# A change to a kernel

A Trainium2 kernel in Tile for eight cores. Each change is traced through the code before it is run; then its result is given, and at the end why.

## The inputs

From the reference program:

~~~python
kernel_name = 'mk_macaron_d2_jaxref_r8_441be5'
~~~

The reference program's inputs, by name, type and shape, before any split over the cores:

~~~text
L0_attn_x: bfloat16 [8, 512, 128]
L0_attn_qkv_weight: bfloat16 [384, 128]
L0_attn_qkv_weight_mask: bfloat16 [384, 128]
L0_attn_out_weight: bfloat16 [128, 128]
L0_attn_out_weight_mask: bfloat16 [128, 128]
L0_attn_out_bias: bfloat16 [128]
L0_attn_out_bias_mask: bfloat16 [128]
L0_ffn_W_base: bfloat16 [128, 128]
L0_ffn_b_base: bfloat16 [128]
L0_ffn_Wd1: bfloat16 [8, 128, 32]
L0_ffn_bd1: bfloat16 [8, 32]
L0_ffn_Wd2: bfloat16 [8, 32, 128]
L0_ffn_bd2: bfloat16 [8, 128]
L0_ffn_Wa_down: bfloat16 [8, 128, 64]
L0_ffn_ba_down: bfloat16 [8, 64]
L0_ffn_Wa_up: bfloat16 [8, 64, 128]
L0_ffn_ba_up: bfloat16 [8, 128]
L1_attn_conv_kernel: bfloat16 [3, 1, 128]
L1_attn_A_log: bfloat16 [128, 16]
L1_attn_W_bc: bfloat16 [128, 32]
L1_attn_b_bc: bfloat16 [32]
L1_attn_Dcoeff: bfloat16 [128]
L1_attn_W_dt: bfloat16 [128, 64]
L1_attn_b_dt: bfloat16 [64]
L1_attn_W_dtp: bfloat16 [64, 128]
L1_attn_b_dtp: bfloat16 [128]
L1_ffn_gate_w: bfloat16 [128, 8]
L1_ffn_bias: bfloat16 [8]
L1_ffn_up_w: bfloat16 [8, 128, 512]
L1_ffn_up_b: bfloat16 [8, 512]
L1_ffn_down_w: bfloat16 [8, 512, 128]
L1_ffn_down_b: bfloat16 [8, 128]
L1_ffn_sw_up: bfloat16 [128, 512]
L1_ffn_sb_up: bfloat16 [512]
L1_ffn_sw_down: bfloat16 [512, 128]
L1_ffn_sb_down: bfloat16 [128]
~~~

## The kernel

This version passes the check below. Parts that the changes do not touch are left out, as marked.

~~~python
from contextlib import ExitStack
import numpy as np
import ml_dtypes
import concourse.bass as bass
from concourse import mybir
F32 = mybir.dt.float32
BF = mybir.dt.bfloat16
I32 = mybir.dt.int32
U32 = mybir.dt.uint32
A = mybir.AluOpType
AF = mybir.ActivationFunctionType
X = mybir.AxisListType.X
# ... lines 13 to 37 left out
def kernel(tc, ins, outs):
    nc = tc.nc
    V, S, G, T, SY = nc.vector, nc.scalar, nc.gpsimd, nc.tensor, nc.sync
# ... lines 41 to 45 left out
    with (
        tc.sbuf_pool(name="cp", bufs=1) as cp,
        tc.sbuf_pool(name="wp", bufs=2) as wp,
        tc.sbuf_pool(name="w1", bufs=1) as w1,
        ExitStack() as outer,
    ):
        P = {}
        def psum(stack, tag, nbig, nacc, nsmall):
            P["big"] = stack.enter_context(tc.psum_pool(name="pb" + tag, bufs=nbig))
            P["acc"] = stack.enter_context(tc.psum_pool(name="pa" + tag, bufs=nacc))
            P["small"] = stack.enter_context(tc.psum_pool(name="ps" + tag, bufs=nsmall))
        def big(dt=F32):
            return P["big"].tile([128, 1024], dt, name="big")
        def accum(shape=(128, 512), dt=F32):
            return P["acc"].tile(list(shape), dt, name="accum")
        def small(shape=(128, 512), dt=F32):
            return P["small"].tile(list(shape), dt, name="small")
# ... lines 63 to 100 left out
        hb = cp.tile([128, 128], BF, name="hb")
        SY.dma_start(out=hb[:], in_=ins[L0F + "b_base"][:].partition_broadcast(128))
# ... lines 103 to 150 left out
        onesf = cp.tile([128, 1], F32, name="onesf")
        V.memset(onesf[:], 1.0)
# ... lines 153 to 155 left out
        xa = [cp.tile([128, 2, 128], F32, name=f"xa{h}") for h in range(2)]
        xc = [cp.tile([128, 2, 128], F32, name=f"xc{h}") for h in range(2)]
        def vecprep(vr, name):
            pv = small((128, 32), BF)
# ... lines 160 to 166 left out
        Ghi = cp.tile([128, 2, 128], BF, name="Ghi")
        Glo = cp.tile([128, 2, 128], BF, name="Glo")
        cbl = cp.tile([128, 2], F32, name="cbl")
        b2 = cp.tile([128, 8], F32, name="b2")
        sq = cp.tile([128, 8], F32, name="sq")
        nlen = cp.tile([128, 1], F32, name="nlen")
        V.memset(nlen[:], -512.0)
        gm = cp.tile([128, 2, 128], F32, name="gm")
        bb = cp.tile([128, 8], BF, name="bb")
        cbm = cp.tile([128, 2, 4], F32, name="cbm")
        def warm(n):
            if n > 0:
                pt = big()
                for _ in range(n):
                    T.matmul(pt[:, 0:512].rearrange("p (a c) -> p a c", a=4), lhsT=wz[:], rhs=wz[:].unsqueeze(1).to_broadcast([128, 4, 128]), start=True, stop=True)
        def prep_g():
            pw = small((128, 256), BF)
            for g in range(2):
                T.transpose(pw[:, g * 128:(g + 1) * 128], Wd2[:, g, :], ident)
            pwv = pw[:].rearrange("p (g c) -> p g c", g=2)
            V.tensor_copy(out=W2T[:], in_=pwv)
            V.tensor_scalar(out=W2n[:], in0=W2T[:], scalar1=-2.0, scalar2=None, op0=A.mult)
            return None
        def prep_gg():
            pg = big()
            for g in range(2):
                T.matmul(pg[:, g * 128:(g + 1) * 128], lhsT=W2T[:, g, :], rhs=W2T[:, g, :], start=(g == 0), stop=(g == 1), skip_group_check=True)
            return pg
# ... lines 195 to 201 stand in the diff
            for g in range(2):
                T.matmul(pb[:, g * 4:g * 4 + 4], lhsT=W2T[:, g, :], rhs=bb[:, 4 * g:4 * g + 4], start=(g == 0), stop=(g == 1), skip_group_check=True)
            V.tensor_scalar(out=b2[:], in0=P["bd2c"], scalar1=2.0, scalar2=None, op0=A.mult)
            V.tensor_tensor(out=sq[:], in0=P["bd2c"], in1=P["bd2c"], op=A.mult)
            V.scalar_tensor_tensor(out=cbm[:], in0=pb[:].rearrange("p (g c) -> p g c", g=2), scalar=2.0,
                                   in1=esum.unsqueeze(1).to_broadcast([128, 2, 4]), op0=A.mult, op1=A.mult)
# ... lines 208 to 210 left out
        def prep_bt():
            pw = big(BF)
            for c in range(4):
                T.transpose(pw[:, c * 128:(c + 1) * 128], gwt[:, c, :], ident)
            S.copy(out=WT[:].rearrange("p c o -> p (c o)"), in_=pw[:, 0:512])
        def prep_b():
            for c in range(4):
                V.scalar_tensor_tensor(out=gwt[:, c, :], in0=wqm[:, c, :], scalar=0.0, in1=wq[:, c, :], op0=A.is_gt, op1=A.mult)
            V.scalar_tensor_tensor(out=ob[:, 0, :], in0=ob[:, 1, :], scalar=0.0, in1=ob[:, 0, :], op0=A.is_gt, op1=A.mult)
# ... lines 220 to 226 left out
        def prep_c():
            G.memset(wpad[:], 0.0)
            G.memset(wpad[:, :, 8:9], 1.0)
            V.tensor_tensor(out=gw[:], in0=gw[:], in1=gwr[:], op=A.subtract)
            V.tensor_copy(out=gw[0:1, :], in_=gb[:])
        def prep_up(es):
            for e in es:
                V.tensor_tensor(out=upw[:, e, :], in0=upw[:, e, :], in1=r0[:, e, :], op=A.subtract)
                G.tensor_copy(out=upw[0:1, e, :], in_=r0[0:1, e, :])
# ... lines 236 to 246 left out
        def prep_rep():
            bbc = P["bbc"]
            prp = small((128, 2))
# ... lines 250 to 252 left out
        def prep_dt():
            pw2 = small((128, 128), BF)
# ... lines 255 to 258 left out
        def prep_wc():
            wdtT, bdt, vb = P["wdtT"], P["bdt"], P["vb"]
            pw3 = small((128, 132))
# ... lines 262 to 264 left out
            V.tensor_tensor(out=bc[:], in0=vb[:, 3:4], in1=pw3[:, 128:129], op=A.add)
        def prep_sel():
            G.tensor_copy(out=wrep[:], in_=wbc[:].rearrange("p (a n) -> p a n", a=2).unsqueeze(3).to_broadcast([128, 2, 16, 8]))
# ... lines 268 to 270 left out
            for g in range(16):
                G.tensor_tensor(out=asel[:, g, :, :], in0=esel[:, g, :].rearrange("p (n d) -> p n d", d=8),
                                in1=nega[:].unsqueeze(2).to_broadcast([128, 16, 8]), op=A.mult)
        H = (slice(0, 256), slice(256, 512))
        ACTE, PEE, DVEE = mybir.EngineType.Activation, mybir.EngineType.PE, mybir.EngineType.DVE
        xn1 = [cp.tile([128, 2, 128], BF, name=f"xn1{h}") for h in range(2)]
        for t_ in xn1:
            G.memset(t_[:, :, 0:1], 1.0)
        def layernorm(src, one=None, act=False, between=None):
            mv, rs = ln_stats(src, act)
            if between is not None:
                between()
            return ln_apply(src, mv, rs, one)
        def ln_stats(src, act=False):
            st = wp.tile([128, 2, 6], F32, name="st")
            mv = wp.tile([128, 2, 2], F32, name="mv")
            ve = wp.tile([128, 2], F32, name="ve")
            rs = wp.tile([128, 2], F32, name="rs")
            for t in range(2):
                V.bn_stats(out=st[:, t, :], in_=src[:, t, :])
            for t in range(2):
                V.bn_aggr(out=mv[:, t, :], in_=st[:, t, :])
            if act:
                S.activation(out=ve[:], in_=mv[:, :, 1], func=AF.Ln, bias=epsc[:])
                S.activation(out=rs[:], in_=ve[:], func=AF.Exp, scale=-0.5)
            else:
                G.tensor_scalar(out=ve[:], in0=mv[:, :, 1], scalar1=EPS, scalar2=None, op0=A.add)
                G.tensor_tensor(out=rs[:], in0=ve[:], in1=nhalf[:, 0:2], op=A.pow)
            return mv, rs
        def ln_apply(src, mv, rs, one=None):
            xn = wp.tile([128, 2, 128], BF, name="xn") if one is None else xn1[one]
            lo = 0 if one is None else 1
            for t in range(2):
                V.tensor_scalar(out=xn[:, t, lo:128], in0=src[:, t, lo:128], scalar1=mv[:, t, 0:1], scalar2=rs[:, t:t + 1],
                                op0=A.subtract, op1=A.mult)
            return xn
        def xpose(xn, wide=False):
            p = big(BF) if wide else small((128, 256), BF)
            for t in range(2):
                T.transpose(p[:, t * 128:(t + 1) * 128], xn[:, t, :], ident)
            return p[:, 0:256]
        def bias_add(x, b):
            G.tensor_tensor(out=x[:], in0=x[:], in1=b.unsqueeze(1).to_broadcast([128, 2, 128]), op=A.add)
        class L0:
# ... lines 315 to 320 left out
            def norm(self, h, lnsrc=None, act=True):
                xn = layernorm(self.x[h] if lnsrc is None else lnsrc, act=act)
                bias_add(self.x[h], hb[:])
                return xn
            def hidden(self, h, xn, wide=True):
                xT = self.xT[h]
                p = xpose(xn, wide)
                V.tensor_scalar(out=xT[:], in0=p, scalar1=1.0, scalar2=0.0, op0=A.mult, op1=A.add, accum_out=self.sx[h][:])
            def hidden_mm(self, h, act=True, wide=True):
                if act == 2:
                    p = big()
                    ph = [p[:, 0:256], p[:, 512:768]]
                else:
                    ph = [big()[:, 0:256] if wide else small((128, 256))[:] for g in range(2)]
                for g in range(2):
                    if g == 0 or wide:
                        T.matmul(ph[g], lhsT=Wd1[:, 4 * g:4 * g + 4, :].rearrange("p e h -> p (e h)"), rhs=self.xT[h][:], start=True, stop=True)
                for g in range(2):
                    if g == 1 and not wide:
                        T.matmul(ph[g], lhsT=Wd1[:, 4 * g:4 * g + 4, :].rearrange("p e h -> p (e h)"), rhs=self.xT[h][:], start=True, stop=True)
                    if act == 2 or (act and g == 0):
                        S.activation(out=self.hT[h][g][:], in_=ph[g], func=AF.Relu, bias=P["bd1c"][:, g:g + 1])
                    else:
# ... lines 344 to 350 stand in the diff
                T.matmul(pr[:, sl], lhsT=W2n[:, g, :], rhs=xT[:], start=True, stop=False)
                T.matmul(pr[:, sl], lhsT=Ghi[:, g, :], rhs=hT[:], start=False, stop=False)
                T.matmul(pr[:, sl], lhsT=Glo[:, g, :], rhs=hT[:], start=False, stop=True)
                junk = wp.tile([128, 256], BF, name="junk")
                V.scalar_tensor_tensor(out=junk[:], in0=pr[:, sl], scalar=cbl[:, g:g + 1], in1=hT[:], op0=A.add, op1=A.mult,
                                       accum_out=self.ls[h][:, g:g + 1])
            def front(self, h, lnsrc=None, act=True):
                xn = self.norm(h, lnsrc, act)
                self.hidden(h, xn)
                self.hidden_mm(h, act)
                self.loss(h)
            def tail(self, after=lambda h: None, wait=lambda: None, fill=0, late=lambda: None):
                pl = accum((1, 8))
                T.matmul(pl[:], lhsT=nlen[:], rhs=sq[:], start=True, stop=False, skip_group_check=True)
                for h in range(2):
                    T.matmul(pl[:], lhsT=self.sx[h][:], rhs=b2[:], start=False, stop=False, skip_group_check=True)
                    for g in range(2):
                        T.matmul(pl[:, 4 * g:4 * g + 4], lhsT=self.ls[h][:, g:g + 1], rhs=nesum, start=False, stop=(h == 1 and g == 1), skip_group_check=True)
                mx = wp.tile([1, 8], F32, name="mx")
                ix = wp.tile([1, 8], U32, name="ix")
                V.max_with_indices(out_max=mx[:], out_indices=ix[:], in_=pl[:])
                wauf = Wau[:].rearrange("p e o -> p (e o)")
                wadf = Wad[:].rearrange("p e r -> p (e r)")
                pos = []
                for h in range(2):
                    po = big()
                    for t in range(2):
                        sl = slice(t * 128, (t + 1) * 128)
                        T.matmul(po[:, sl], lhsT=self.xT[h][:, sl], rhs=Wbase[:], start=(t == 0), stop=False, skip_group_check=True)
                    pos.append(po)
                wait()
                idx = nc.values_load(ix[0:1, 0:1], engines=[PEE, ACTE], min_val=0, max_val=7, skip_runtime_bounds_check_because="max_index over eight values is in 0..7")
                pa = small((64, 512))
                for h in range(2):
                    T.matmul(pa[:, H[h]], lhsT=wadf[:, bass.ds(idx * 64, 64)], rhs=self.xT[h][:], start=True, stop=True)
                warm(fill)
                for h in range(2):
                    S.activation(out=aT[0:64, H[h]], in_=pa[:, H[h]], func=AF.Relu, bias=P["bac"][:, bass.ds(idx, 1)])
                for h in range(2):
                    for t in range(2):
                        sl = slice(t * 128, (t + 1) * 128)
                        T.matmul(pos[h][:, sl], lhsT=aT[0:65, h * 256 + t * 128:h * 256 + t * 128 + 128], rhs=wauf[0:65, bass.ds(idx * 128, 128)],
                                 start=False, stop=(t == 1), skip_group_check=True)
                late()
                for h in range(2):
                    for t in range(2):
                        V.scalar_tensor_tensor(out=self.dst[h][:, t, :], in0=pos[h][:, t * 128:(t + 1) * 128], scalar=0.5, in1=self.x[h][:, t, :],
                                               op0=A.mult, op1=A.add)
                    after(h)
# ... lines 400 to 402 left out
        G.memset(kz[:], 0.0)
        va = cp.tile([128, 4, 16, 9], BF, name="va")
        ot = cp.tile([128, 4, 128], BF, name="ot")
        okc = cp.tile([128, 2], F32, name="okc")
# ... lines 407 to 415 left out
        def at_xT(h, xn, wide):
            bias_add(xa[h], ob[:, 0, :])
            p = xpose(xn, wide)
            xT = wp.tile([128, 256], BF, name="axT")
            V.tensor_copy(out=xT[:], in_=p)
            return xT
        def at_exp(hooks):
            steps = [(ih, jp, m, gp) for ih in range(2) for jp in range(2) for m in range(4) for gp in range(2)]
            n = len(steps) // 2
            def qk(i):
                ih, jp, m, gp = steps[i]
                pst = big()
# ... lines 428 to 435 left out
            for i, (ih, jp, m, gp) in enumerate(steps):
                if i % n == 0:
                    po = accum((128, 2, 144))
                pe = wp.tile([128, 2, 2, 256], BF, name="pe", bufs=3)
                S.activation(out=pe[:].rearrange("p u j i -> p (u j i)"), in_=psts[i][:], func=AF.Exp, scale=SCALE)
                if i + 3 < len(steps):
                    psts.append(qk(i + 3))
# ... lines 443 to 453 left out
        def at_norm(k, po):
            pv4 = po[:].rearrange("p b (h c) -> p b h c", c=9)
            den = pv4[:, :, :, 8]
            rc = wp.tile([128, 2, 16], F32, name="rc")
# ... lines 458 to 461 left out
            ge = wp.tile([128, 2, 16], F32, name="ge")
            V.tensor_scalar(out=ge[:], in0=den, scalar1=DEN_LO, scalar2=None, op0=A.is_ge)
            ok = wp.tile([128, 2, 16], F32, name="ok")
            V.scalar_tensor_tensor(out=ok[:], in0=den, scalar=DEN_HI, in1=ge[:], op0=A.is_le, op1=A.mult, accum_out=okc[:, k:k + 1])
        def at_flip(k, wide=True):
            p = xpose(ot[:, 2 * k:2 * k + 2, :], wide)
            oT = wp.tile([128, 256], BF, name="oT")
            V.tensor_copy(out=oT[:], in_=p)
            return oT
        def at_proj(k, oT):
            pp = small((128, 256))
            for t in range(2):
                sl = slice(t * 128, (t + 1) * 128)
                T.matmul(pp[:, sl], lhsT=oT[:, sl], rhs=WT[:, 3, :], start=True, stop=True)
            for t in range(2):
                V.tensor_tensor(out=xc[k][:, t, :], in0=pp[:, t * 128:(t + 1) * 128], in1=xa[k][:, t, :], op=A.add)
        def at_true_max():
            qa = w1.tile([128, 512], BF, name="qa")
            V.tensor_tensor(out=qa[:], in0=qm[:, 0, :], in1=qm[:, 1, :], op=A.add)
            V.tensor_tensor(out=qa[:], in0=qa[:], in1=qm[:, 2, :], op=A.add)
            V.tensor_tensor(out=qa[:], in0=qa[:], in1=qm[:, 3, :], op=A.add)
            with tc.For_i(0, 16) as h:
                qz = w1.tile([128, 512], BF, name="qz")
                V.tensor_scalar(out=qz[:], in0=qa[:], scalar1=hmask[:, bass.ds(h, 1)], scalar2=None, op0=A.mult)
                for ib in range(4):
                    s2 = big()
                    T.matmul(s2[:, 0:512], lhsT=qz[:, ib * 128:(ib + 1) * 128], rhs=kT[:], start=True, stop=True)
                    nm = wp.tile([128, 1], F32, name="nm")
                    V.reduce_max(out=nm[:], in_=s2[:, 0:512], axis=X)
                    V.tensor_scalar(out=nm[:], in0=nm[:], scalar1=-SCALE, scalar2=None, op0=A.mult)
                    p2 = wp.tile([128, 512], BF, name="p2")
                    dn = wp.tile([128, 1], F32, name="dn")
                    S.activation(out=p2[:], in_=s2[:, 0:512], func=AF.Exp, bias=nm[:], scale=SCALE, accum_out=dn[:])
                    pt = small((128, 512), BF)
                    for jb in range(4):
                        T.transpose(pt[:, jb * 128:(jb + 1) * 128], p2[:, jb * 128:(jb + 1) * 128], ident)
                    p2t = wp.tile([128, 512], BF, name="p2t")
                    V.tensor_copy(out=p2t[:], in_=pt[:])
                    o2 = small((128, 8))
# ... lines 501 to 503 left out
                    V.reciprocal(out=dn[:], in_=dn[:])
                    V.tensor_scalar(out=ot[:, ib, bass.ds(h * 8, 8)], in0=o2[:], scalar1=dn[:], scalar2=None, op0=A.mult)
        upf = upw[:].rearrange("p e i -> p (e i)")
        dnf = dnw[:].rearrange("p e i -> p (e i)")
        class MoE:
# ... lines 509 to 516 left out
            def flip(self, h, xn):
                p = xpose(xn)
                V.tensor_copy(out=self.xT[h][:], in_=p)
            def clear(self):
                for a in self.acc:
                    G.memset(a[:], 0.0)
# ... lines 523 to 527 left out
            def gate_mm(self, h):
                pz = small((128, 2, 8))
# ... lines 530 to 532 left out
            def score(self, pz):
                sg = wp.tile([128, 2, 8], F32, name="sg")
                S.activation(out=sg[:], in_=pz[:], func=AF.Tanh, scale=0.5)
                return sg
            def mask(self, h, pz):
                m8 = wp.tile([128, 2, 8], F32, name="m8")
# ... lines 539 to 543 left out
            def weigh_ops(self, h, sg):
                wv = self.wv[h]
                sm = wp.tile([128, 2], F32, name="sm")
                return [
                    lambda: V.scalar_tensor_tensor(out=wv[:], in0=sg[:], scalar=1.0, in1=self.mk[h][:], op0=A.add, op1=A.mult),
                    lambda: V.reduce_sum(out=sm[:], in_=wv[:], axis=X),
                    lambda: V.tensor_scalar(out=sm[:], in0=sm[:], scalar1=2e-6, scalar2=None, op0=A.add),
                    lambda: V.reciprocal(out=sm[:], in_=sm[:]),
                    lambda: (V.tensor_tensor(out=wv[:], in0=wv[:], in1=sm[:].unsqueeze(2).to_broadcast([128, 2, 8]), op=A.mult),
                             G.tensor_copy(out=wpad[:, 2 * h:2 * h + 2, 0:8], in_=wv[:])),
                ]
            def tokens(self, halves):
                pcn = small((1, 8))
                n = len(halves) * 2
                for i, (h, t) in enumerate((h, t) for h in halves for t in range(2)):
                    T.matmul(pcn[:], lhsT=onesf[:], rhs=self.mk[h][:, t, :], start=(i == 0), stop=(i == n - 1))
# ... lines 560 to 563 left out
            def rank_ops(self, pcn, prior=None):
# ... lines 565 to 567 left out
                both = wp.tile([1, 16], F32, name="both")
                pk = w1.tile([1, 1], F32, name="pkf")
                pki = w1.tile([1, 1], I32, name="pki")
                self.key, self.kx, self.ix, self.pk = key, kx, ix, pki
                def keys():
                    if prior is None:
                        V.tensor_tensor(out=key[:], in0=pcn[:], in1=order, op=A.add)
                    else:
                        V.scalar_tensor_tensor(out=key[:], in0=prior[:], scalar=2.0 ** -10, in1=pcn[:], op0=A.mult, op1=A.add)
# ... lines 577 to 589 left out
            def up(self, e, h, amid=None):
                shared = isinstance(e, int)
                h2 = wp.tile([128, 4, 256], BF, name="h2s", bufs=2) if shared else wp.tile([128, 4, 256], BF, name="h2", bufs=4)
                pu = big()
                for c in range(4):
                    T.matmul(pu[:, c * 256:(c + 1) * 256], lhsT=upf[:, c * 128:c * 128 + 8 * 512 + 128][:, bass.ds(e * 512, 128)],
                             rhs=self.xT[h][:], start=True, stop=True)
                    if c == 1 and amid is not None:
                        amid()
                S.activation(out=h2[:].rearrange("p c i -> p (c i)"), in_=pu[:], func=AF.Gelu)
                return h2
            def down(self, e, h2, pd, first=True):
                for t in range(2):
                    sl = slice(t * 128, (t + 1) * 128)
                    for c in range(4):
                        T.matmul(pd[:, sl], lhsT=h2[:, c, sl], rhs=dnf[:, c * 128:c * 128 + 8 * 512 + 128][:, bass.ds(e * 512, 128)],
                                 start=(first and c == 0 and t == 0), stop=(c == 3), skip_group_check=True)
            def shared_up(self, h):
                return self.up(8, h)
            def shared_bias(self, h):
                pw = small((128, 256), BF)
                for t in range(2):
                    T.transpose(pw[:, t * 128:(t + 1) * 128], wpad[:, 2 * h + t, :], ident)
                wT = wp.tile([128, 256], BF, name="wT")
                V.tensor_copy(out=wT[:], in_=pw[:])
                return wT
            def shared_end(self, h, pd, wT, init=True):
                for t in range(2):
                    sl = slice(t * 128, (t + 1) * 128)
                    T.matmul(pd[:, sl], lhsT=wT[:, sl], rhs=dnb[:], start=False, stop=True, skip_group_check=True)
                acc = self.acc[h][:].rearrange("p t d -> p (t d)")
                if init:
                    V.tensor_copy(out=acc, in_=pd[:])
                else:
                    V.tensor_tensor(out=acc, in0=pd[:], in1=acc, op=A.add)
            def index(self, k):
                return nc.values_load(self.ix[0:1, k:k + 1], engines=[PEE, DVEE], min_val=0, max_val=7,
                                      skip_runtime_bounds_check_because="max_index over eight values is in 0..7")
            def slot(self, e, h, init=False):
                h2 = self.up(e, h)
                pd = accum((128, 256))
                self.down(e, h2, pd)
                return lambda: self.combine(e, h, pd, init)
            def combine(self, e, h, pd, init):
                for f in self.combine_ops(e, h, pd, init):
                    f()
            def combine_ops(self, e, h, pd, init=False):
                return [lambda t=t: self.combine_t(e, h, pd, init, t) for t in range(2)]
            def combine_t(self, e, h, pd, init, t):
# ... lines 639 to 642 left out
                if init:
                    V.tensor_scalar(out=acc[:, t, :], in0=pd[:, sl], scalar1=w, scalar2=None, op0=A.mult)
                else:
                    V.scalar_tensor_tensor(out=acc[:, t, :], in0=pd[:, sl], scalar=w, in1=acc[:, t, :], op0=A.mult, op1=A.add)
            def rest(self, halves, more4, more6, after=lambda: None):
                with tc.If(more4, preferred_fallthrough_block=False):
# ... lines 649 to 657 left out
                    after()
# ... lines 659 to 661 left out
            def final_ops(self, h):
                acc = self.acc[h]
                ma = wp.tile([128, 2], F32, name="ma")
                return [
                    lambda: V.tensor_reduce(out=ma[:], in_=acc[:], axis=X, op=A.max, apply_absolute_value=True),
                    lambda: V.tensor_scalar(out=ma[:], in0=ma[:], scalar1=2.0, scalar2=2e-5, op0=A.mult, op1=A.add),
                    lambda: V.reciprocal(out=ma[:], in_=ma[:]),
                ] + [lambda t=t: V.scalar_tensor_tensor(out=self.dst[h][:, t, :], in0=acc[:, t, :], scalar=ma[:, t:t + 1], in1=self.x[h][:, t, :],
                                                        op0=A.mult, op1=A.add) for t in range(2)]
# ... lines 671 to 678 left out
        be = cp.tile([128, 16, 258], BF, name="be")
        vg = cp.tile([128, 16, 256], BF, name="vg")
        hs0 = cp.tile([128, 16, 258], BF, name="hs0")
        G.memset(al[:, :, 0:2], 0.0)
        G.memset(al[:, :, 257:258], 0.0)
        G.memset(be[:, :, 0:2], 0.0)
        G.memset(be[:, :, 257:258], 0.0)
# ... lines 686 to 688 left out
        def mb_conv(a, b):
            n = b - a
            pc = small()
            for k in range(3):
                T.matmul(pc[:, 0:n], lhsT=cdiag[:, k, :], rhs=xp[:, a + k:b + k], start=(k == 0), stop=(k == 2))
            th = wp.tile([128, 257], F32, name="th")
# ... lines 695 to 698 left out
        def mb_dt(a, b, pc, th):
            n = b - a
            V.tensor_tensor(out=u2[:, a:b], in0=th[:, 0:n], in1=pc[:, 0:n], op=A.mult)
            pd = small()
            T.matmul(pd[:, 0:n], lhsT=Wc[:], rhs=u2[:, a:b], start=True, stop=True)
            et = wp.tile([128, 257], F32, name="et")
            S.activation(out=et[:, 0:n], in_=pd[:, 0:n], func=AF.Exp, bias=bc[:])
            S.activation(out=dt[:, a:b], in_=et[:, 0:n], func=AF.Ln, bias=1.0)
        def mb_bc(a, b):
            n = b - a
            pbc, pcc = accum(), small()
# ... lines 710 to 714 left out
        def mb_v(a, b, pbc):
            V.tensor_tensor(out=v[:, a:b], in0=dt[:, a:b], in1=xp[:, 1 + a:1 + b], op=A.mult)
            V.tensor_scalar(out=Br[:, a:b], in0=pbc[:, 0:b - a], scalar1=bcrep[:, 0:1], scalar2=None, op0=A.add)
        def lhs(w, g):
            return w[:, g, :, :].rearrange("p n d -> p (n d)")
        def mb_alpha(q, c, apart=False):
            n, a = LEN[c], BEG[c]
            b = a + n
            if apart:
                pa, pv = accum()[:], small()[:]
            else:
                pg = big()
                pa, pv = pg[:, 0:512], pg[:, 512:1024]
# ... lines 728 to 737 left out
        def mb_scan(q, c, eng=None):
# ... lines 739 to 741 left out
            else:
                hst = wp.tile([128, 2, 258], BF, name="hs", bufs=3)
                hs = hst[:]
            flat = lambda ap: ap.rearrange("p k l -> p (k l)")
            V.tensor_tensor_scan(out=flat(hs), data0=flat(al[:, 2 * q:2 * q + 2, :]), data1=flat(be[:, 2 * q:2 * q + 2, :]),
                                 initial=0.0, op0=A.mult, op1=A.add)
            (eng or G).tensor_tensor(out=chs[:, 2 * q:2 * q + 2, a:a + n], in0=hs[:, :, 2:2 + n],
                                     in1=Cr[:, a:a + n].unsqueeze(1).to_broadcast([128, 2, n]), op=A.mult)
        def mb_mid_alpha():
            pg = small((128, 32))
            for g in range(16):
                T.matmul(pg[:, g:g + 1], lhsT=lhs(asel, g), rhs=dt[:, 255:256], start=True, stop=True)
            for g in range(16):
                T.matmul(pg[:, 16 + g:17 + g], lhsT=esel[:, g, :], rhs=v[:, 255:256], start=True, stop=True)
            alm = wp.tile([128, 16], F32, name="alm")
            S.activation(out=alm[:], in_=pg[:, 0:16], func=AF.Exp)
            return alm, pg
        def mb_mid(alm, pg):
            bem = wp.tile([128, 16], F32, name="bem")
            h255 = be[:, :, 1]
            return [
                lambda: V.tensor_tensor(out=bem[:], in0=pg[:, 16:32], in1=Br[:, 255:256].to_broadcast([128, 16]), op=A.mult),
                lambda: V.tensor_tensor(out=alm[:], in0=alm[:], in1=hs0[:, :, 256], op=A.mult),
                lambda: V.tensor_tensor(out=h255, in0=alm[:], in1=bem[:], op=A.add),
                lambda: V.tensor_tensor(out=chs[:, :, 255], in0=h255, in1=Cr[:, 255:256].to_broadcast([128, 16]), op=A.mult),
            ]
        def mb_y(h, py, lo=0, hi=16):
# ... lines 769 to 777 left out
        def mb_add(h, py):
            for t in range(2):
                V.tensor_tensor(out=xc[h][:, t, :], in0=py[:, t * 128:(t + 1) * 128], in1=xa[h][:, t, :], op=A.add)
# ... lines 781 to 786 left out
        M = lambda *e: tc.manual_schedule(engines=set(e))
# ... lines 788 to 790 left out
        G.tensor_scalar(out=hb[:], in0=hb[:], scalar1=0.5, scalar2=None, op0=A.mult)
        for h in range(2):
            G.tensor_tensor(out=xa[h][:], in0=xb[:, h, :, :], in1=hb[:].unsqueeze(1).to_broadcast([128, 2, 128]), op=A.add)
        fa, fc = L0(xa, xa), L0(xc, xa)
        fr = []
        with M(ACTE, PEE, DVEE):
            warm(8)
            lns = [ln_stats(xb[:, h, :, :], act=True) for h in range(2)]
            xns = [ln_apply(xb[:, 0, :, :], *lns[0])]
            prep_g()
            warm(1)
            fa.hidden(0, xns[0])
# ... lines 803 to 812 stand in the diff
            fa.loss(0)
            fa.loss(1)
            fa.tail(lambda h: fr.append(ln_stats(xa[h], act=True)), lambda: (prep_b(), warm(2)), 1, prep_bt)
            warm(8)
            xT = at_xT(0, ln_apply(xa[0], *fr[0]), True)
            warm(1)
            pk, pq = big(), big()
            for c, p in ((1, pk), (0, pq)):
                T.matmul(p[:, 0:256], lhsT=WT[:, c, :], rhs=xT[:], start=True, stop=True)
            pk, pq = pk[:, 0:256], pq[:, 0:256]
            at_kz(0, 0, pk, S.copy)
            at_qm(0, 0, pq)
            at_kz(0, 1, pk, S.copy)
            S.copy(out=kT[:, H[0]], in_=pk)
            for g in (2, 3):
                at_kz(0, g, kT[:, H[0]], G.tensor_copy)
            at_qm(0, 1, pq)
            at_v(0, xT, small((128, 256)))
            xn = ln_apply(xa[1], *fr[1])
            at_qm(0, 2, pq)
            at_qm(0, 3, pq)
        def front1a():
            fr.append(at_xT(1, xn, False))
        def front1b():
            pkq = small()
            for c in (1, 0):
                T.matmul(pkq[:, 256 - 256 * c:512 - 256 * c], lhsT=WT[:, c, :], rhs=fr[2][:], start=True, stop=True)
            V.tensor_copy(out=kT[:, H[1]], in_=pkq[:, 0:256])
            for g in range(4):
                at_kz(1, g, kT[:, H[1]], G.tensor_copy)
# ... lines 843 to 845 left out
        with M(ACTE, PEE):
            at_exp({
                -1: front1a,
                0: front1b,
                2: lambda: at_v(1, fr[2], small((128, 256))),
# ... lines 851 to 854 left out
                10: prep_wc,
                11: lambda: prep_up([8, 0, 1, 2, 3]),
                13: lambda: prep_up([4, 5, 6, 7]),
                17: lambda: st8.update(oT=at_flip(0, False)),
                18: lambda: (at_proj(0, st8["oT"]), st8.update(xn=fc.norm(0, act=False))),
                23: lambda: fc.hidden(0, st8["xn"], wide=False),
                24: lambda: fc.hidden_mm(0, act=False, wide=False),
# ... lines 862 to 875 stand in the diff
            for h in range(2):
                at_proj(h, at_flip(h))
            for h in range(2):
                fc.front(h)
        first.close()
        psum(outer, "2", 2, 2, 2)
        xo = [w1.tile([128, 2, 128], BF, name=f"xo{h}") for h in range(2)]
        md, mf = MoE(xa, xa), MoE(xc, xo)
# ... lines 884 to 890 stand in the diff
                md.flip(h, xns[h])
            sgs, pz = [], [md.gate_mm(0)]
            for f in md.mask(0, pz[0]):
                f()
            def second():
                pz.append(md.gate_mm(1))
                for f in md.mask(1, pz[1]):
                    f()
                sgs.append(md.score(pz[0]))
            h2s = [md.up(8, 0, second)]
            sgs.append(md.score(pz[1]))
            md.rank(md.tokens([0, 1]))
            h2s.append(md.up(8, 1))
            pds = small((128, 256))
            md.down(8, h2s[0], pds)
            for h in range(2):
                md.weigh(h, sgs[h])
            val, es = md.leaders(mybir.ALL_ENGINES)
        md.rest((0, 1), val >= 5 * 4096, lambda: val >= 7 * 4096)
        with M(ACTE, PEE, DVEE):
            U = [md.up(e, 0) for e in es]
            p = [accum((128, 256)), accum((128, 256))]
            md.down(es[0], U[0], p[0])
            md.combine(es[0], 0, p[0], False)
            U.append(md.up(es[0], 1))
            md.down(es[1], U[1], p[1])
            wT = md.shared_bias(0)
            md.combine(es[1], 0, p[1], False)
            md.shared_end(0, pds, wT, init=False)
            p.append(accum((128, 256)))
            md.down(es[2], U[2], p[2])
            md.combine(es[2], 0, p[2], False)
            p.append(accum((128, 256)))
            md.down(es[3], U[3], p[3])
            md.combine(es[3], 0, p[3], False)
            U.append(md.up(es[1], 1))
            md.final(0)
            ln0 = ln_stats(xa[0])
            U.append(md.up(es[2], 1))
            p.append(accum((128, 256)))
            md.down(es[0], U[4], p[4])
            md.combine(es[0], 1, p[4], False)
            pds = small((128, 256))
            md.down(8, h2s[1], pds)
            U.append(md.up(es[3], 1))
            wT = md.shared_bias(1)
            xn = ln_apply(xa[0], *ln0)
            px = xpose(xn)
            p.append(accum((128, 256)))
            md.down(es[1], U[5], p[5])
            md.shared_end(1, pds, wT, init=False)
            mb_in(0, px)
            S.preload_act_table_set(EXPLN)
            cv = mb_conv(0, 255)
            md.combine(es[1], 1, p[5], False)
            for k in (2, 3):
                p.append(accum((128, 256)))
                md.down(es[k], U[4 + k], p[4 + k])
                md.combine(es[k], 1, p[4 + k], False)
            mb_dt(0, 255, *cv)
            md.final(1)
            pbc = mb_bc(0, 255)
            mb_v(0, 255, pbc[0])
            mb_alpha(0, 0, True)
            mb_c(0, 255, pbc[1])
            ln1 = ln_stats(xa[1], act=True)
            mb_be(0, 0)
            mb_scan(0, 0)
            mb_alpha(1, 0)
            xn = ln_apply(xa[1], *ln1)
            mb_be(1, 0)
            mb_alpha(2, 0)
            mb_in(1, xpose(xn), True)
# ... lines 964 to 968 left out
        with M(ACTE, DVEE, PEE):
# ... lines 970 to 973 left out
            mb_be(3, 0, G)
# ... lines 975 to 984 left out
            mb_be(6, 0, G)
# ... lines 986 to 1000 left out
            mb_be(2, 1, G)
            mid[3]()
            py = mb_y(0, accum((128, 256)))
# ... lines 1004 to 1006 left out
            mb_be(5, 1, G)
            mb_scan(2, 1)
            mb_add(0, py)
            xn = mf.norm(0, act=True, between=lambda: mb_scan(3, 1))
# ... lines 1011 to 1014 left out
            mf.flip(0, xn)
# ... lines 1016 to 1022 left out
            pd = accum((128, 256))
            mf.down(8, h2, pd)
            weave(mf.rank_ops(pcn, md.key), mf.weigh_ops(0, sg))
            mb_be(7, 1)
            wT = mf.shared_bias(0)
            mb_scan(6, 1)
            mf.shared_end(0, pd, wT)
            mb_scan(7, 1, V)
            py = mb_y(1, small((128, 256)), 0, 12)
            val, es = mf.leaders(mybir.ALL_ENGINES)
        mf.rest((0,), val >= 5 * 4096, lambda: val >= 7 * 4096)
        with M(ACTE, DVEE, PEE):
            h2s = [mf.up(es[0], 0)]
            mb_y(1, py, 12)
            h2s.append(mf.up(es[1], 0))
            h2s.append(mf.up(es[2], 0))
            pdA, pdB = accum(), accum()
            pds = [pd[:, sl] for sl in H for pd in (pdA, pdB)]
            dn = lambda i: mf.down(es[i], h2s[i], pds[i], first=(i < 2))
            cb = [f for i in range(4) for f in mf.combine_ops(es[i], 0, pds[i])]
            dn(0)
            h2s.append(mf.up(es[3], 0))
            mb_add(1, py)
            xn = mf.norm(1)
            cb[0]()
            mf.flip(1, xn)
            cb[1]()
            dn(1)
# ... lines 1051 to 1056 left out
            hu = [mf.up(e, 1) for e in es[:2]]
            dn(2)
            dn(3)
            hu.append(mf.up(8, 1))
            tot = mf.tokens([1])
            pd = [small((128, 256))]
            mf.down(es[0], hu[0], pd[0])
            weave(mf.weigh_ops(1, sg), cb[4:8])
            u4 = w1.tile([1, 1], I32, name="u4")
            u6 = w1.tile([1, 1], I32, name="u6")
            def beyond(u, r):
                uj = wp.tile([1, 8], F32, name="uj")
                V.scalar_tensor_tensor(out=uj[:], in0=mf.key[:], scalar=mf.kx[:, r:r + 1], in1=tot[:], op0=A.is_lt, op1=A.mult, accum_out=u[:])
            hu.append(mf.up(es[2], 1))
            weave(mf.final_ops(0), [lambda: beyond(u4, 3), lambda: beyond(u6, 5)])
            wT = mf.shared_bias(1)
            hu.append(mf.up(es[3], 1))
            pd.append(accum((128, 256)))
            mf.down(es[1], hu[1], pd[1])
            pd.append(accum((128, 256)))
            mf.down(8, hu[2], pd[2])
            mf.combine(es[0], 1, pd[0], True)
            mf.combine(es[1], 1, pd[1], False)
            mf.shared_end(1, pd[2], wT, init=False)
            BC = "counts of at most 1024 picks"
            load = lambda u: nc.values_load(u[0:1, 0:1], min_val=0, max_val=1 << 12, skip_runtime_bounds_check_because=BC)
            pd.append(small((128, 256)))
            mf.down(es[2], hu[3], pd[3])
            mf.combine(es[2], 1, pd[3], False)
            more4 = load(u4)
            pd.append(accum((128, 256)))
            mf.down(es[3], hu[4], pd[4])
            mf.combine(es[3], 1, pd[4], False)
# ... lines 1090 to 1099 left out
~~~

## The check

Each version is built for the chip and then run in the instruction-level simulator with its race detector on. The run must end, and the outputs must be finite and agree with the reference within bounds. A version can fail by a data race, a semaphore race, a deadlock, NaN or inf, wrong values, a read of memory that it has not written, or a refusal by the build. The simulator fills memory that was never written with NaN and refuses most reads of bytes that still belong to an earlier tile. Tile gives a tile its slot at its first write; tiles of one tag take their slots in the order in which the code first writes them, while other ready work may be reordered; a deadlock over slots is found when the kernel is built.

## Change 1, to the kernel above

~~~diff
--- before.py
+++ after.py
@@ -195,7 +195,6 @@
         def prep_h(pg):
             V.tensor_tensor(out=gm[:], in0=pg[:, 0:256].rearrange("p (g c) -> p g c", g=2), in1=blk.unsqueeze(1).to_broadcast([128, 2, 128]), op=A.mult)
             S.copy(out=Ghi[:], in_=gm[:])
-            G.tensor_tensor(out=Glo[:], in0=gm[:], in1=Ghi[:], op=A.subtract)
         def prep_s():
             V.tensor_copy(out=bb[:], in_=P["bd2c"])
             pb = small((128, 8))
@@ -344,7 +343,7 @@
                         V.tensor_scalar(out=self.hT[h][g][:], in0=ph[g], scalar1=P["bd1c"][:, g:g + 1], scalar2=0.0, op0=A.add, op1=A.max)
             def loss(self, h, wide=True):
                 for g in range(2):
-                    self.loss_g(h, g, big() if wide and g == 0 else small())
+                    self.loss_g(h, g, big() if wide and (g == 0 or h == 1) else small())
             def loss_g(self, h, g, pr):
                 xT, hT = self.xT[h], self.hT[h][g]
                 sl = slice(0, 256)
@@ -803,10 +802,11 @@
             pg = prep_gg()
             vec = vecprep(vra, "veca")
             P["bd1c"], P["bd2c"], P["bac"] = vec[:, 0:2], vec[:, 2:10], vec[0:64, 10:18]
+            prep_h(pg)
             fa.hidden_mm(0, 2)
             xns.append(ln_apply(xb[:, 1, :, :], *lns[1]))
-            prep_h(pg)
             fa.hidden(1, xns[1])
+            V.tensor_tensor(out=Glo[:], in0=gm[:], in1=Ghi[:], op=A.subtract)
             prep_s()
             fa.hidden_mm(1, 2)
             warm(1)
@@ -862,14 +862,25 @@
                 26: lambda: fc.loss_g(0, 0, small()),
                 28: lambda: fc.loss_g(0, 1, small()),
             })
-        oT1 = at_flip(1)
-        pok = accum((1, 2))
-        T.matmul(pok[:], lhsT=onesf[:], rhs=okc[:], start=True, stop=True)
-        at_proj(1, oT1)
-        oki = wp.tile([1, 1], I32, name="oki")
-        okj = wp.tile([1, 2], F32, name="okj")
-        V.tensor_scalar(out=okj[:], in0=pok[:], scalar1=1.0, scalar2=0.0, op0=A.mult, op1=A.add, accum_out=oki[:])
-        fc.front(1)
+        with M(ACTE, PEE, DVEE):
+            warm(3)
+            oT1 = at_flip(1)
+            warm(1)
+            at_proj(1, oT1)
+            pok = accum((1, 2))
+            T.matmul(pok[:], lhsT=onesf[:], rhs=okc[:], start=True, stop=True)
+            ln1 = ln_stats(xc[1], act=True)
+            oki = wp.tile([1, 1], I32, name="oki")
+            okj = wp.tile([1, 2], F32, name="okj")
+            V.tensor_scalar(out=okj[:], in0=pok[:], scalar1=1.0, scalar2=0.0, op0=A.mult, op1=A.add, accum_out=oki[:])
+            warm(8)
+            xn = ln_apply(xc[1], *ln1)
+            bias_add(xc[1], hb[:])
+            fc.hidden(1, xn)
+            warm(2)
+            fc.hidden_mm(1)
+            fc.loss(1)
+            warm(2)
         good = nc.values_load(oki[0:1, 0:1], min_val=0, max_val=8192, skip_runtime_bounds_check_because="a count of 8192 flags")
         with tc.If(good < 8192, preferred_fallthrough_block=False):
             at_true_max()
@@ -884,7 +895,7 @@
         md.clear()
         with M(ACTE, PEE, DVEE):
             lns = []
-            fc.tail(lambda h: lns.append(ln_stats(xa[h], act=True)))
+            fc.tail(lambda h: lns.append(ln_stats(xa[h], act=True)), lambda: warm(2), 2, lambda: warm(7))
             xns = [ln_apply(xa[h], *lns[h], one=h) for h in range(2)]
             S.preload_act_table_set(GELU)
             for h in range(2):
~~~

### Trace

1. Hunks in order.
(a) `prep_h`: the GpSimd subtract that fills `Glo` is removed.
(b) `L0.loss`: for h == 1 the g = 1 tile comes from `big()` instead of `small()`.
(c) First block: `prep_h(pg)` moves before `fa.hidden_mm(0, 2)`, and a VectorE subtract into `Glo` is placed after `fa.hidden(1, xns[1])`.
(d) The code after `at_exp` gets a `with M(ACTE, PEE, DVEE):` block, with `fc.front(1)` written out, `ln_stats(..., act=True)` and warm matmuls using tag "big".
(e) `fc.tail` in the second PSUM phase gets `wait = warm(2)`, `fill = 2` and `late = warm(7)`; each takes a `big()` tile.

2. Hunks (a) and (c): who writes `Glo`, and before which read? The writer is `V.tensor_tensor(out=Glo[:], in0=gm[:], in1=Ghi[:], op=A.subtract)`. `gm` is written by VectorE in `prep_h`, and `Ghi` by `S.copy(out=Ghi[:], in_=gm[:])`. Both are traced earlier, so Tile orders the subtract after them. The first reader is `T.matmul(pr[:, sl], lhsT=Glo[:, g, :], ...)` in `fa.loss(0)`, which comes later. Shapes are [128, 2, 128] throughout, with fp32 minus bf16 into bf16. All three operands are in SBUF, which VectorE may read and write. The bytes have a writer before the reader.

3. Could the new engine orders in (c) form a cycle? VectorE reaches the `Glo` subtract after `fa.hidden(1, ...)` and needs ScalarE's copy of `Ghi`. That copy stands in `prep_h`, now ahead of the Relu activations of `hidden_mm(0, 2)`. It needs only `gm`, made from `pg`. The matmuls of `prep_gg` precede it on TensorE. `pg` now ends its life in `prep_h`, before `hidden_mm(0, 2)` asks for its `big()`. That is one live big tile fewer than before, so this place closes.

4. Hunk (b): how many big tiles does `loss(1)` hold? Each `loss_g` writes its tile with three matmuls and reads it with one `scalar_tensor_tensor`. Both reads stand inside their own `loss_g`. The output is 256 fp32 columns starting at column 0, so 1 KiB inside the first of the tile's two banks. A later big tile waits only on earlier reads, so no cycle arises. The `psum` call for the first phase is in lines left out, so its number of slots is not printed. The argument does not need it.

5. Hunk (d): tiles in the new block. `warm(3)` takes a big tile nobody reads, released after its own matmuls. `at_flip(1)` takes a big tile through `xpose(..., wide=True)`, read by the `oT` copy. `warm(1)` takes another. `at_proj` writes a small tile and reads it at once into `xc[1]`. `pok` is an accum tile, read once by the `okj` instruction. `xc[1]` is written before `ln_stats(xc[1], act=True)`. `bias_add(xc[1], hb[:])` comes after `ln_apply` reads it, the same order that `norm` had. No tile here waits on an instruction placed after its own demand. `oki` is still written before `values_load`, and `good` still gates `at_true_max`.

6. Hunk (e): which pool is in force? The lines between are `first.close()`, then `psum(outer, "2", 2, 2, 2)`, then `xo`, `md`, `mf`, `md.clear()` and the block with `fc.tail`. The signature is `psum(stack, tag, nbig, nacc, nsmall)`, so `P["big"]` has `bufs=2`. A [128, 1024] fp32 tile is 4 KiB per partition, two banks. Two of them use 4 banks, and 2 accum plus 2 small use 4 more: 8 of the 8 banks that the Trainium skill's PSUM page gives. There is no spare bank behind these slots.

7. `fc.tail` by hand. `pl` is an accum tile, read by `max_with_indices`. Then the loop `for h in range(2): po = big()` runs:
h = 0: matmuls from `self.xT[0]` write po0, taking big slot 0.
h = 1: matmuls write po1, taking big slot 1.
Both are kept in `pos`. Their last readers are `V.scalar_tensor_tensor(out=self.dst[h][:, t, :], in0=pos[h][...])` at the end of `tail`.

8. Next comes `wait()`, now `warm(2)`: `pt = big()` followed by two matmuls into `pt[:, 0:512]`. This is the third big tile of a two-slot tag. Could it get a slot? The first release is po0's, which needs the two VectorE reads for h = 0. Those reads need the second matmuls `T.matmul(pos[h][:, sl], lhsT=aT[0:65, ...], ..., start=False, ...)`. These in turn need `aT`, which needs `pa`, whose matmuls come after `wait()` in the code.

9. Could TensorE run the later matmuls first and leave `pt` waiting? The block is `with M(ACTE, PEE, DVEE):`, where `M` is `tc.manual_schedule(engines=set(e))`, so TensorE's order in it is the written one. The first matmul into `pt` stands ahead of the `pa` matmuls and the `pos` completions on TensorE. The cycle is: `pt` write waits for release of po0; the release waits for the VectorE read of po0; that read waits for the second po0 matmul; that matmul stands behind the `pt` write on TensorE.

10. Does the same shape in `fa.tail` contradict this? There the hooks `warm(2)`, fill 1 and `prep_bt` also ask for a big tile while two `pos` are live, so the passing code needs at least three big slots in the first phase. `at_exp` keeps scores ahead with `psts.append(qk(i + 3))`, which fits three. The second phase has two, and the old `fc.tail` call passed no `wait`, `fill` or `late`, so it held exactly two. The difference in the constant explains why one passes and the other does not.

11. The `fill` hook meets the same wall: `warm(fill)` with fill = 2 after the `pa` matmuls; `late()` = `warm(7)` only waits for the final reads, as the second `pos` matmuls stand ahead of it. Each asks for a big tile while po0 and po1 are unread. Earlier big tiles cannot help, as the slots are occupied by `pos` itself.

12. Weighing. Hunks (a) to (d) show no fault in the printed lines. Hunk (e) asks for a third big tile in a two-slot pool, ahead of the TensorE work that would free one. This holds on every schedule that keeps the written TensorE order and does not depend on data. Slot deadlocks are found when the kernel is built, so the forecast is that the build stops on a deadlock over the "big" slots in `fc.tail`, before any value is computed.

Verdict before the run: it deadlocks (chance of passing: 4 in 100).

### Result

The version deadlocked.

~~~text
concourse.bass_interp.DeadlockException: Deadlock detected!
Tile big_1461 (needed by I-1462, InstMatmult from kernel.py::181) is waiting for a slot of tag 'big' (without tag= or offset=, a tile's tag is its name) of pool 'pb2' (bufs=2); all of that tag's slots are held by big_1455, big_1458.
If the tiles on a line above must be live at the same time, raise bufs= for their tag or give some of them another tag.
Core 0, ins I-1463, InstMatmult from kernel.py::181 deadlocked waiting for instruction I-1462, InstMatmult from kernel.py::181 to start in instruction I-1463
Core 0, ins I-1466, InstTensorLoad from kernel.py::381 deadlocked waiting for instruction I-1463, InstMatmult from kernel.py::181 to start in instruction I-1466
Core 0, ins I-1469, InstMatmult from kernel.py::384 deadlocked waiting for instruction I-1466, InstTensorLoad from kernel.py::381 to start in instruction I-1469
Core 0, ins I-1470, InstMatmult from kernel.py::384 deadlocked waiting for instruction I-1469, InstMatmult from kernel.py::384 to start in instruction I-1470
Core 0, ins I-1470, InstMatmult from kernel.py::384 deadlocked waiting for instruction I-1466, InstTensorLoad from kernel.py::381 to start in instruction I-1470
Core 0, ins I-1472, InstMatmult from kernel.py::181 deadlocked waiting for instruction I-1470, InstMatmult from kernel.py::384 to start in instruction I-1472
Core 0, ins I-1472, InstMatmult from kernel.py::181 deadlocked waiting for instruction I-1462, InstMatmult from kernel.py::181 to start in instruction I-1472
Core 0, ins I-1474, InstActivation from kernel.py::387 deadlocked waiting for instruction I-1469, InstMatmult from /opt
~~~

## Trying a fix

Steps 8 and 9 found it: `big_1461` is `pt` of the `wait` hook's `warm(2)`, whose matmuls are I-1462 and I-1463; `big_1455` and `big_1458` are the two `po` tiles. I-1472, the `fill` matmul, is step 11's case. The message is cut after "/opt".

~~~diff
--- before.py
+++ after.py
@@ -175,7 +175,7 @@
         bb = cp.tile([128, 8], BF, name="bb")
         cbm = cp.tile([128, 2, 4], F32, name="cbm")
-        def warm(n):
+        def warm(n, new=big):
             if n > 0:
-                pt = big()
+                pt = new()
                 for _ in range(n):
                     T.matmul(pt[:, 0:512].rearrange("p (a c) -> p a c", a=4), lhsT=wz[:], rhs=wz[:].unsqueeze(1).to_broadcast([128, 4, 128]), start=True, stop=True)
@@ -359,5 +359,5 @@
                 self.hidden_mm(h, act)
                 self.loss(h)
-            def tail(self, after=lambda h: None, wait=lambda: None, fill=0, late=lambda: None):
+            def tail(self, after=lambda h: None, wait=lambda: None, fill=0, late=lambda: None, pad=big):
                 pl = accum((1, 8))
                 T.matmul(pl[:], lhsT=nlen[:], rhs=sq[:], start=True, stop=False, skip_group_check=True)
@@ -383,5 +383,5 @@
                 for h in range(2):
                     T.matmul(pa[:, H[h]], lhsT=wadf[:, bass.ds(idx * 64, 64)], rhs=self.xT[h][:], start=True, stop=True)
-                warm(fill)
+                warm(fill, pad)
                 for h in range(2):
                     S.activation(out=aT[0:64, H[h]], in_=pa[:, H[h]], func=AF.Relu, bias=P["bac"][:, bass.ds(idx, 1)])
@@ -896,5 +896,5 @@
         with M(ACTE, PEE, DVEE):
             lns = []
-            fc.tail(lambda h: lns.append(ln_stats(xa[h], act=True)), lambda: warm(2), 2, lambda: warm(7))
+            fc.tail(lambda h: lns.append(ln_stats(xa[h], act=True)), lambda: warm(2, accum), 2, lambda: warm(7, accum), accum)
             xns = [ln_apply(xa[h], *lns[h], one=h) for h in range(2)]
             S.preload_act_table_set(GELU)
~~~

All three hooks keep their matmuls but take one-bank `accum` tiles. Of that tag's two slots only `pl` holds one, until `max_with_indices`, which the index load needs anyway; each warm tile ends with its own matmuls. `po` keeps both big slots, and PSUM stays at 8 banks. `fa.tail` keeps its big tiles. The remaining risk is a fault in the values or in left-out lines that the deadlock hid. Chance of passing: 88 in 100.

The patched version was refused by the build.

~~~text
(TensorScalarPtr: I-1160)Source Kernel "test_kernel:timed_kernel"File "kernel.py",line 875 [INTERNAL_ERROR] [NCC_IXCG995] DveReadAccumulator output must be a floating-point type, but it is Dtype::int32 - Please open a support ticket at https:/issues/new. You may also be able to obtain more information using the 'XLA_IR_DEBUG' and 'XLA_HLO_DEBUG' environment variables.
~~~

### A second try, on top of the first

The first try's cause stands: the "big" deadlock is gone, and a build refusal that it hid now shows. Counted from the hunk header, line 875 is the `okj` instruction, whose `accum_out=oki[:]` writes an I32 tile. An accumulator output is a second instruction that reads the accumulator; the Trainium skill's page on DVE scalar operands says that this read fails a type check on int32, which is what "DveReadAccumulator" reports. The change moved this instruction into the new block without altering its operands, so why the earlier version was accepted is not shown by the message. A repair can accumulate in fp32 and convert separately, since `values_load` needs the integer. `beyond` has the same form: its `accum_out=u[:]` goes to `u4` and `u6`, both I32. It is mended too.

~~~diff
--- before.py
+++ after.py
@@ -872,6 +872,7 @@
             ln1 = ln_stats(xc[1], act=True)
             oki = wp.tile([1, 1], I32, name="oki")
-            okj = wp.tile([1, 2], F32, name="okj")
-            V.tensor_scalar(out=okj[:], in0=pok[:], scalar1=1.0, scalar2=0.0, op0=A.mult, op1=A.add, accum_out=oki[:])
+            okj = wp.tile([1, 3], F32, name="okj")
+            V.tensor_scalar(out=okj[:, 0:2], in0=pok[:], scalar1=1.0, scalar2=0.0, op0=A.mult, op1=A.add, accum_out=okj[:, 2:3])
+            V.tensor_copy(out=oki[:], in_=okj[:, 2:3])
             warm(8)
             xn = ln_apply(xc[1], *ln1)
@@ -1078,5 +1079,7 @@
             def beyond(u, r):
                 uj = wp.tile([1, 8], F32, name="uj")
-                V.scalar_tensor_tensor(out=uj[:], in0=mf.key[:], scalar=mf.kx[:, r:r + 1], in1=tot[:], op0=A.is_lt, op1=A.mult, accum_out=u[:])
+                uf = wp.tile([1, 3], F32, name="okj")
+                V.scalar_tensor_tensor(out=uj[:], in0=mf.key[:], scalar=mf.kx[:, r:r + 1], in1=tot[:], op0=A.is_lt, op1=A.mult, accum_out=uf[:, 0:1])
+                V.tensor_copy(out=u[:], in_=uf[:, 0:1])
             hu.append(mf.up(es[2], 1))
             weave(mf.final_ops(0), [lambda: beyond(u4, 3), lambda: beyond(u6, 5)])
~~~

Both accumulator reads now write fp32, and a copy fills each integer tile before its load. The sums are counts of at most 8192 and 1024, exact in fp32. `uf` shares the two "okj" slots, whose earlier tile is long read, so no tag is added; `okj` grows from 8 to 12 bytes. The chief risk is another integer accumulator in a left-out line, or a fault in values that the refusal hid. Chance of passing: 80 in 100.

The patched version passed the check.

The run confirms that the `accum` fillers and the fp32 sums together pass the check; the patched version was not run on a chip. The patch cures the slot cycle and clears the refusal. It adds a conversion copy after the `okj` sum and one in `beyond`, which is called twice, and the fillers in `fc.tail` now wait for slots of "accum" instead of "big". It keeps all three fillers and gives up no part of the change. The edit in `beyond` is not proven: no run tested it alone, and no message names it.

## Why change 1 failed

Under a written engine order, when all slots of a tag are held, an instruction that needs another slot must not stand ahead of work on its own engine on which every release of those slots depends. Here the engine is TensorE. The order comes from `with M(ACTE, PEE, DVEE):`, the limit from the 2 in `psum(outer, "2", 2, 2, 2)`. Before the change, `fc.tail` got only its `after` hook, which takes no big tile.

The second fault has its own rule, as the message puts it: the read of the VectorE accumulator must write a floating-point type; here the sum wanted as an integer is gathered in fp32 and converted by a further instruction. The refused line gave `accum_out=oki[:]`, an I32 tile, directly. That line stood with the same operands in the kernel that passed, and so did the like form in `beyond`. The runs therefore show what the build refuses here, but not what let the same form through before, nor whether the move into the manually ordered block brought the refusal out.

On a chip. The build stops while the instructions are being ordered, so no program exists and nothing reaches a chip.

The trace in hindsight. The forecast of a deadlock was right, and steps 6 to 9 decided it.

Step 10's "at least three big slots in the first phase" is an inference, since that `psum` call is in lines left out; the printed `fa.tail` hooks, which passed, support it. Step 11 names the later fillers; the patched version has none of them on "big", and no run tested them alone.

Step 12's "Hunks (a) to (d) show no fault in the printed lines" fell short: once the deadlock was gone, the build refused the `okj` instruction, which hunk (d) had moved. Step 5 checked that `oki` is written before its load, but not the type in which the accumulator writes it.

To carry over. When a filler or hook that allocates a tile is passed into a routine under manual order, count that tag's live tiles at the hook against the `bufs` of the pool in force at that call, not at another call of the routine. When a line is moved, check its operand types again too, and gather a VectorE accumulator output that is wanted as an integer in fp32 before converting it.
